# A change to a kernel

A Trainium2 kernel in raw Bass. Each change is traced through the code before it is run; then its result is given, and at the end why.

## The inputs

From the reference program:

~~~python
kernel_name = 'mk_gnn_resnorm_d2_gnn_r16_2f83c0'
~~~

The reference program's inputs, by name, type and shape:

~~~text
x: float32 [2500, 128]
src: int32 [82500]
dst: int32 [82500]
edge_attr_100: float32 [82500, 100]
edge_weight: float32 [82500]
L0_gnn_mlp_w1: float32 [6, 100, 128]
L0_gnn_mlp_b1: float32 [6, 128]
L0_gnn_mlp_w2: float32 [6, 128, 128]
L0_gnn_mlp_b2: float32 [6, 128]
L0_gnn_conv_w1: float32 [6, 128, 128]
L0_gnn_conv_w2: float32 [6, 128, 128]
L0_gnn_conv_b2: float32 [6, 128]
L0_gnn_lin_w: float32 [6, 128, 128]
L0_gnn_lin_b: float32 [6, 128]
L1_gnn_W1: float32 [3, 128, 128]
L1_gnn_b1: float32 [3, 128]
L1_gnn_W2: float32 [3, 128, 128]
L1_gnn_b2: float32 [3, 128]
L1_gnn_eps: float32 [3]
~~~

## The kernel

This version passes the check below. Parts that the changes do not touch are left out, as marked.

~~~python
import concourse.bass as bass
from concourse import mybir
from contextlib import ExitStack
import math
P = 128
N = 2500
E = 82500
F = 128
G = 100
L0 = 6
L1 = 3
TPG = 4
GE = TPG * P
M = 4
U = 24
J = U // M
NIT = 7
BLK = 125
BLOCKS = -(-N // BLK)
# ... lines 20 to 31 stand in the diff
BT = BG * TPG
NG = BG * L0 * NIT
EP = NG * GE
FAR = 4096
REC = 104
# ... lines 37 to 39 left out
COL_LOCAL, COL_DST, COL_CUT = 101, 102, 103
WIN, PWIN = 32, 128
KMAX = N // WIN + 1
CH = 512
NCH = -(-N // CH)
NP = NCH * CH
START_MAX = N
NCOL = N + WIN
# ... lines 48 to 59 stand in the diff
RANK_CHUNKS = [(b, min(b + RANK_BLOCKS, BLOCKS)) for b in range(0, BLOCKS, RANK_BLOCKS)]
# ... lines 61 to 64 left out
LN_EPS = 1e-5
EW_W1, EW_W2, EW_N = 0, F, 2 * F
ONES_ROW = 96
G1 = 112
NW_CW2, NW_LIN, NW_NEXT, NW_CB2, NW_LB, NW_N = 0, F, 2 * F, 3 * F, 3 * F + 1, 3 * F + 2
# ... lines 70 to 72 left out
def use_of(u):
    return u // M * (M - 1) + u % M - 1
def permuted(u):
    return u % M == 0
def gnn_program(nc, xT_d, srcc_d, dst_d, plan_d, ew_d, attr_d, rec_d, edge_w_d, b2_d, first_w_d, node_w_d, gin_w_d,
                ident_d, iota_d, out_d):
    f32, i32, bf16, i16 = mybir.dt.float32, mybir.dt.int32, mybir.dt.bfloat16, mybir.dt.int16
    ACT, ALU, AX = mybir.ActivationFunctionType, mybir.AluOpType, mybir.AxisListType
# ... lines 81 to 85 left out
    with ExitStack() as ctx:
        def sb(name, shape, dt=f32):
            return ctx.enter_context(nc.sbuf_tensor(name, shape, dt))
        def psum(name, n):
            return [ctx.enter_context(nc.psum_tensor(f"{name}{i}", [P, 512], f32)) for i in range(n)]
        def sem(name):
            return ctx.enter_context(nc.semaphore(name))
        def slot_sems(name, n=M):
            return [sem(f"{name}{i}") for i in range(n)]
        hT = sb("hT", [P, NP])
        aggT = sb("aggT", [P, AGG])
        ident_lane = sb("ident_lane", [P, P + 1])
        ident, lane = ident_lane[:, 0:P], ident_lane[:, P:P + 1]
        mean_mat = sb("mean_mat", [P, P])
# ... lines 100 to 104 left out
        early_now = sb("early_now", [P, NIT], i32)
        slack = sb("slack", [P, 1])
        sorted_dst = sb("sorted_dst", [P, 1])
# ... lines 108 to 113 stand in the diff
        eps1 = sb("eps1", [P, 1])
# ... lines 115 to 121 stand in the diff
        prel = sb("prel", [P, PT])
        pcut = sb("pcut", [P, PT])
# ... lines 124 to 130 stand in the diff
        span_i = sb("span_i", [P, 1], i32)
        span_s = sb("span_s", [P, 1], i32)
        passes = sb("passes", [P, 1], i32)
        counts = sb("counts", [P, NB + 1, NCOL], bf16)
        src_all = sb("src_all", [P, NG * TPG], i32)
# ... lines 136 to 139 left out
        TABLES, ALL = (4 * TPG + 5) * NG, (NB + 1) * NCOL // 2
# ... lines 141 to 143 left out
        rec, at = after(TABLES, RT * REC)
# ... lines 145 to 158 left out
        rec = rec.rearrange("p (t r) -> p t r", r=REC)
# ... lines 160 to 169 left out
        ones_mat = sb("ones_mat", [P, P], bf16)
# ... lines 171 to 176 left out
        most_edges = sb("most_edges", [P, NCH + 1])
        most_edges_i = sb("most_edges_i", [P, 1], i32)
        buffers = sb("buffers", [P, AS + 2, GE])
        attr = buffers[0:G1, 0:AS]
        select = buffers[:, AS:AS + 2]
        xT = buffers[:, 0:NCH, :].rearrange("p c n -> p (c n)")
# ... lines 183 to 185 left out
        src_f, block_f, limits = (spare[:, spare_at + i * RT:spare_at + i * RT + n] for i, n in
                                  enumerate((RT, RT, BLOCKS + 1)))
        tile_block = spare[:, 3 * GE + 64:3 * GE + 64 + PT]
        pends_all = spare[:, 5 * GE:5 * GE + 2 * PT]
        rows = sb("rows", [P, RS, GE])
        stage = rows[:, 0:NCH, :]
        plan = rows[:, NCH, 0:NG + NIT]
# ... lines 193 to 200 left out
        xc = sb("xc", [P, 2, GE])
        first_w = xc[:, 1, 0:F]
        ex_msg = sb("ex_msg", [P, 4, GE])
        ex, msg = ex_msg[:, 0:2, :], ex_msg[:, 2:4, :]
        stage_one, step_one = ex[:, 0, :], ex[:, 1, :]
        hid = sb("hid", [P, 3, GE])
        lg = msg
# ... lines 208 to 213 left out
        ps_h, ps_w, (ps_a, ps_g) = (psum(name, 2) for name in ("ps_h", "ps_w", "ps_a"))
        ps_turn = [ps_a, ps_g]
        ps_rank = ps_h + ps_w + ps_turn
# ... lines 217 to 222 stand in the diff
        ends_reduced, cosine_done, ready = sem("ends_reduced"), sem("cosine_done"), sem("ready")
        length_set, rec_in, perm_clear = sem("length_set"), sem("rec_in"), sem("perm_clear")
        buckets_set, rank_sum, rank_used = sem("buckets_set"), sem("rank_sum"), sem("rank_used")
        rec_set, scattered, pends_set, pends_reduced = (sem(s) for s in
# ... lines 227 to 236 left out
        attr_in, rows_in = slot_sems("attr_in", AS), slot_sems("rows_in", RS)
# ... lines 238 to 253 left out
        proj_done, proj_copied = sem("proj_done"), sem("proj_copied")
        n_prod1, n_clamp, n_exp, n_act, n_ssp, n_prod2 = (sem(s) for s in
            ("n_prod1", "n_clamp", "n_exp", "n_act", "n_ssp", "n_prod2"))
        turned, staged, rest_done = sem("turned"), sem("staged"), sem("rest_done")
# ... lines 258 to 265 stand in the diff
            ("each_idx", "each_rows", "each_hot", "each_agg", "each_add", "each_slice"))
        table_blocks = [bass.AP(tensor=t.tensor, offset=0, ap=[[F, P], [BLK * F, BLOCKS], [1, F]]) for t in table_d]
        table_rows = [t.rearrange("(c j p) f -> c p j f", j=CH // P, p=P) for t in table_d]
        def load_starts(engine, starts, first, most):
            return nc.values_load_multi_w_load_instructions(starts[0:1, bass.ds(first, TPG)], engines=(engine,),
                                                            min_val=0, max_val=most,
                                                            skip_runtime_bounds_check_because="clamped where written")[1]
        def load_start(engine, starts, at, most):
            return nc.values_load_multi_w_load_instructions(starts[0:1, bass.ds(at, 1)], engines=(engine,),
                                                            min_val=0, max_val=most,
                                                            skip_runtime_bounds_check_because="clamped where written")[1][0]
# ... lines 277 to 282 left out
            def did(self, op):
                op.then_inc(self.sem, 1)
                self.n += 1
            def sync(self):
                self.eng.wait_ge(self.sem, self.n)
        class Uses:
# ... lines 289 to 299 left out
            def value(self, u):
# ... lines 301 to 305 left out
            def wait_step(self, sem, u):
                self.eng.wait_ge(sem, self.reg(U, u + 1))
            def wait_permuted(self, sem, u):
                self.eng.wait_ge(sem, self.value(u))
            def wait_count(self, sem, j):
                self.eng.wait_ge(sem, self.reg(BG, j + 2))
            def wait_attr(self, u):
                self.eng.wait_ge(attr_in[u % AS], self.reg(J, u // M + 1, 16))
            def wait_select(self, u):
# ... lines 315 to 327 stand in the diff
            return min(CH, N - c * CH)
        def col(t, c):
            return t[:, c * CH:(c + 1) * CH]
        def load_early(eng, it, least=0):
            return eng.value_load(early_now[0:1, bass.ds(it, 1)], min_val=least, max_val=EARLY)
        def load_most_edges(eng):
            eng.wait_ge(counts_ready, 1)
# ... lines 335 to 421 left out
        def _(pool):
# ... lines 423 to 444 left out
            pool.partition_all_reduce(pends_all, pends, P, RMAX).then_inc(pends_reduced, 1)
            K = load_passes(pool)
            def gather(layer, half):
                pool.wait_ge(table_in, layer * (16 * NCH) + 16 * NCH)
                pool.sem_inc(gate, 1)
                with pool.Fori(0, K) as k:
                    for it in range(NIT):
                        uses = Uses(pool, layer * (K * NIT) + k * NIT + it)
                        for u in range(U):
# ... lines 454 to 463 stand in the diff
                                ).then_inc(rows_in[use % RS], 16)
            with pool.Fori(0, L0 // 2) as pair:
# ... lines 466 to 468 left out
            with pool.If(most > COUNT_MAX):
                with pool.Fori(0, L1) as g:
                    pool.wait_ge(table_in, g * (16 * NCH) + (L0 + 2) * (16 * NCH))
# ... lines 472 to 483 left out
        def _(pe):
# ... lines 485 to 488 left out
            def project(d, c, m, copied):
                pe.wait_ge(proj_copied, copied)
                for j in range(CH // P):
                    mm = pe.matmul(ps_t[d % 2][:, j * P:(j + 1) * P], hT[:, c * CH + j * P:c * CH + (j + 1) * P],
                                   m, start=True, stop=True)
                mm.then_inc(proj_done, 1)
# ... lines 495 to 565 left out
            def chunk_prod1(start, done):
                pe.wait_ge(proj_copied, done + (NCH + 1))
                pe.matmul(ps_t[0], node_w[:, NW_CW2:NW_CW2 + F], aggT[:, bass.ds(start, CH)],
                          start=True, stop=True).then_inc(n_prod1, 1)
# ... lines 570 to 579 left out
            def prime(layer):
# ... lines 581 to 583 left out
                for j in range(2):
                    for t in range(TPG):
                        mm = pe.matmul(ps_w[j][:, t * F:(t + 1) * F], ones_row[:, :], b2_row[:, :], start=(t == 0),
                                       stop=(t == TPG - 1), skip_group_check=True)
                mm.then_inc(primed, 1)
            def late_chunks(layer, first):
                pe.wait_ge(node_w_in, layer * 16 + 16)
                pe.wait_ge(add_done[(U - 1) % M], (layer + 1) * (K * (NIT * J)) + PRIME)
                for c in range(first, NCH + 2):
# ... lines 593 to 599 stand in the diff
                        pe.wait_ge(n_ssp, layer * NCH + d + 1)
                        if d >= first + 2:
                            pe.wait_ge(h_done, layer * NCH + d - 1)
                        pe.matmul(ps_w[d % 2][:, :], node_w[:, NW_LIN:NW_LIN + F], hid[:, d % 2, :],
                                  start=True, stop=True).then_inc(n_prod2, 1)
# ... lines 605 to 611 stand in the diff
                with pe.Fori(0, K) as k:
                    with pe.Fori(0, NIT) as it:
                        uses = Uses(pe, layer * (K * NIT) + k * NIT + it).ready(-1, -5)
                        early_step = load_early(pe, it)
                        for i in range(U):
# ... lines 617 to 635 left out
                            if i == 0:
                                with pe.If(early_step > 0):
                                    early = load_early(pe, it, 1)
# ... lines 639 to 645 stand in the diff
                    uses = Uses(pe, layer * (K * NIT) + k * NIT + (NIT - 1))
                    for i in range(U, U + 4):
                        if i - 2 < U:
                            second_product(uses, NIT - 1, i - 2, layer)
                        aggregate(uses, i - 4)
                with pe.If(load_early(pe, NIT - 1) > 0):
# ... lines 652 to 678 stand in the diff
                if c >= 2:
                    pe.wait_ge(n_act, (g + L0) * NCH + c - 1)
                pe.matmul(ps_h[c % 2][:, :], gin_w[:, GW_W1:GW_W1 + F], xc[:, c % 2, :],
                          start=True, stop=True).then_inc(n_prod1, 1)
            def gin_prod2(g, c):
                pe.wait_ge(n_act, (g + L0) * NCH + c + 1)
                if c >= 2:
                    pe.wait_ge(h_done, (g + L0) * NCH + c - 1)
                pe.matmul(ps_w[c % 2][:, :], gin_w[:, GW_W2:GW_W2 + F], hid[:, c % 2, :],
                          start=True, stop=True).then_inc(n_prod2, 1)
            def turn(g, c):
                if c >= 2 or not isinstance(g, int):
                    pe.wait_ge(staged, g * NCH + c - 1)
                for j in range(CH // P):
                    mm = pe.matmul(ps_turn[c % 2][:, j * P:(j + 1) * P], hT[:, c * CH + j * P:c * CH + (j + 1) * P],
# ... lines 694 to 726 left out
            with pe.Else():
# ... lines 728 to 731 left out
                with pe.Fori(0, L1) as g:
# ... lines 733 to 740 left out
                    for c in range(1, NCH + 1):
# ... lines 742 to 749 left out
                        if c < NCH:
                            sums(g, c, 2, range(NB // 2))
# ... lines 752 to 757 stand in the diff
                if c >= 2:
                    pe.wait_ge(out_copied, c - 1)
                for j in range(CH // P):
                    mm = pe.matmul(ps_t[c % 2][:, j * P:(j + 1) * P], hT[:, c * CH + j * P:c * CH + (j + 1) * P],
                                   ident[:, :], start=True, stop=True)
                mm.then_inc(out_prod, 1)
        @block.scalar
        def _(act):
            act.preload_act_table_set("natural_log_exp_and_others")
            act.sem_inc(proj_copied, 2)
            for s in log_done + seeded + [picked_done]:
                act.sem_inc(s, PRIME)
            def store(rows_of_chunk, c, copies, half):
                def to(table):
                    act.wait_ge(proj_copied, copies + 2)
# ... lines 773 to 781 left out
            def project(table, d, c, half):
                act.wait_ge(proj_done, table * NCH + d + 1)
                act.copy(stage[:, c, :], ps_t[d % 2]).then_inc(proj_copied, 1)
                store(stage[:, c, :], c, table * NCH + d + 1, half)
# ... lines 786 to 804 left out
            def chunk_store(c, done, half):
                act.wait_ge(proj_done, done + NCH)
                act.wait_ge(table_in, (done + (NCH - 1)) * 16)
                act.copy(stage_one, ps_t[0]).then_inc(proj_copied, 1)
                store(stage_one, c, done + NCH, half)
# ... lines 810 to 817 left out
            def late_chunks(layer, first, next_half):
                for c in range(first, NCH + 2):
                    if c < NCH:
                        act.wait_ge(n_clamp, layer * NCH + c + 1)
                        act.activation(xc[:, c % 2, :], xc[:, c % 2, :], ACT.Exp).then_inc(n_exp, 1)
                        act.wait_ge(n_exp, layer * NCH + c + 1)
# ... lines 824 to 830 stand in the diff
                act.wait_ge(primed, layer + 1)
                act.copy(seed_rows[:, :], ps_w[0][:, 0:F]).then_inc(seed_kept, 1)
                act.wait_ge(seed_kept, layer + 1)
                with act.Fori(0, K) as k:
                    with act.Fori(0, NIT) as it:
# ... lines 836 to 838 left out
                        for u in range(U):
# ... lines 840 to 842 left out
# ... lines 843 to 849 stand in the diff
                            act.activation(xc[:, u % 2, :], xc[:, u % 2, :], ACT.Ln, bias=half_col[:, :]
# ... lines 851 to 864 left out
                act.wait_ge(proj_done, layer * NCH + 2 * NCH)
                act.wait_ge(h_kept, layer * NCH + NCH + 1)
                act.dma_start(node_w[:, :], node_w_d[bass.ds(layer + 1, 1)].rearrange("a p t -> (a p) t")
                              ).then_inc(node_w_in, 16)
            act.wait_ge(table_in, (L0 + 1) * NCH * 16)
            def layer_norm(r):
                for c in range(NCH + 3):
                    if c < NCH:
# ... lines 873 to 879 stand in the diff
                        if d >= 2:
                            act.wait_ge(ln_done, r * NCH + d - 1)
                        act.activation(ex[:, d % 2, :], ps_w[d % 2][:, :], ACT.Ln, bias=eps_col[:, :]
                                       ).then_inc(ln_log, 1)
                        act.wait_ge(ln_log, r * NCH + d + 1)
                        act.activation(ex[:, d % 2, :], ex[:, d % 2, :], ACT.Exp, scale=-0.5).then_inc(ln_inv, 1)
                    if c >= 3 and r == 0:
                        act.wait_ge(ln_done, c - 2)
                        act.copy(col(xT, c - 3), col(hT, c - 3)).then_inc(ln_keep, 1)
# ... lines 889 to 911 left out
            with act.Else():
                for c in range(NCH - 1):
                    keep_turned(0, c)
                with act.Fori(0, L1) as g:
# ... lines 916 to 926 left out
                    for c in range(NCH + 1):
# ... lines 928 to 931 left out
                        if c < NCH:
# ... lines 933 to 935 left out
                            act.copy(aggT[:, c * CH:c * CH + nodes_in(c)], ps_t[c % 2][:, 0:nodes_in(c)]
                                     ).then_inc(agg_in, 1)
                    keep_turned(g + 1, NCH - 2)
            layer_norm(1)
            for c in range(NCH):
                act.wait_ge(out_prod, c + 1)
                act.copy(stage[:, c, :], ps_t[c % 2]).then_inc(out_copied, 1)
                act.wait_ge(out_copied, c + 1)
                full = min((N - c * CH) // P, CH // P)
                act.dma_start(out_d[c * CH:c * CH + full * P, :].rearrange("(j p) f -> p j f", p=P),
                              stage[:, c, 0:full * F].rearrange("p (j f) -> p j f", f=F)).then_inc(out_done, 16)
                rest = min(N - c * CH, CH) - full * P
# ... lines 948 to 952 left out
        def _(dve):
# ... lines 954 to 979 left out
            bucket3 = bucket.rearrange("p (b t) -> p b t", t=RT)
            total3 = total.rearrange("p (b t) -> p b t", t=RT)
# ... lines 982 to 988 stand in the diff
            steps.sync()
            dve.tensor_tensor(bucket3, above3[:, 0:BLOCKS, :], above3[:, 1:BLOCKS + 1, :], ALU.subtract
                              ).then_inc(buckets_set, 1)
            steps.did(dve.tensor_reduce(block_f, above3[:, 1:BLOCKS, :].rearrange("p b t -> p t b"), AX.X, ALU.add))
            dve.tensor_scalar(cut[:, :], len_raw, 0.0, CUTOFF, ALU.max, ALU.min).then_inc(length_set, 1)
# ... lines 994 to 1034 left out
            dve.tensor_copy(pos_i, pos_f).then_inc(rec_set, 1)
# ... lines 1036 to 1038 left out
            steps.did(dve.tensor_tensor(cut[:, :], cut[:, :], len_raw, ALU.mult))
# ... lines 1040 to 1048 stand in the diff
                                        tile_start[:, 1:BLOCKS].unsqueeze(1).broadcast_to(after_start), ALU.is_ge))
# ... lines 1050 to 1055 stand in the diff
            steps.did(dve.tensor_scalar(src_part, src_all[:, :], LOW - 1, None, ALU.bitwise_and))
# ... lines 1057 to 1094 left out
            dve.wait_ge(select_set, NP_GROUPS)
            steps.did(dve.tensor_scalar(pbase_f[:, :], dst_read, -1.0, float(FAR), ALU.mult, ALU.add))
            steps.sync()
            dve.scalar_tensor_tensor(out=pends[:, PT:2 * PT], in0=dst_read, scalar=0.0, in1=pbase_f[:, :],
# ... lines 1099 to 1112 stand in the diff
                                               in1=sorted_dst[:, :], op0=ALU.is_lt, op1=ALU.mult))
# ... lines 1114 to 1142 left out
            def add_window(uses, u, it):
                if permuted(u):
# ... lines 1145 to 1147 left out
                    for t in range(TPG):
                        window = aggT[:, bass.ds(starts[t], PWIN)]
                        if t:
                            uses.wait_part(t - 1, u)
# ... lines 1152 to 1158 stand in the diff
                    dve.tensor_tensor(window, window, ps_a[:, 0:WIN], ALU.add).then_inc(add_done[u % M], 1)
            def message(uses, turn, it, u):
# ... lines 1161 to 1168 left out
                dve.tensor_tensor(msg[:, u % 2, :], ps_w[u % 2][:, :], gathered, ALU.mult).then_inc(msg_done[u % M], 1)
                if u % M == 1:
                    weigh(uses, u)
            def clear_shift(layer):
                dve.memset(shift[:, :], 0.0).then_inc(shift_set, 1)
# ... lines 1174 to 1180 stand in the diff
                dve.tensor_scalar(pbase_i[:, PAD:PAD + PT], pbase_f[:, :], pshift[:, :], float(START_MAX), ALU.add,
                                  ALU.min).then_inc(win_set, 1)
                dve.tensor_scalar(shift[:, :], shift[:, :], float(WIN), None, ALU.add).then_inc(win_set, 1)
            def window_ready(turn):
                dve.wait_ge(win_set, turn * 6 + 6)
            def count_slices_now(b, n):
                rel_in, below, inside = (in_window[:, j, :] for j in range(3))
                dve.tensor_copy(rel_count[:, :], rel[:, bass.ds(b * BT, BT)]).then_inc(count_slices, 1)
# ... lines 1189 to 1200 left out
            def count_hot(uses, q, n):
# ... lines 1202 to 1208 left out
                dve.tensor_scalar(low_hot[:, q % 2, :], iota[:, 0:LOW], low_count[:, q:q + 1], None, ALU.is_equal)
# ... lines 1210 to 1223 stand in the diff
                dve.tensor_copy(pcut_now[:, :], pcut[:, bass.ds(pfirst, J * TPG)]).then_inc(slices_set, 1)
                dve.wait_ge(slices_set, n * 4 + 4)
            def chunk_clamp(done):
                dve.wait_ge(n_prod1, done)
                dve.tensor_scalar(step_one, ps_t[0], node_w[:, NW_CB2:NW_CB2 + 1], XCLAMP, ALU.add, ALU.min
                                  ).then_inc(n_clamp, 1)
            def chunk_ssp(done):
                dve.wait_ge(n_act, done)
                dve.scalar_tensor_tensor(out=step_one, in0=ps_t[0], scalar=cb2_ln2[:, :],
                                         in1=step_one, op0=ALU.add, op1=ALU.max).then_inc(n_ssp, 1)
            def chunk_h(start, done):
                dve.wait_ge(n_prod2, done)
                dve.wait_ge(h_kept, done)
                for out, signal in ((step_one, h_done), (hT[:, bass.ds(start, CH)], h_kept)):
                    dve.scalar_tensor_tensor(out=out, in0=ps_t[1], scalar=node_w[:, NW_LB:NW_LB + 1],
                                             in1=hT[:, bass.ds(start, CH)], op0=ALU.add, op1=ALU.add
                                             ).then_inc(signal, 1)
# ... lines 1241 to 1243 left out
            def late_chunks(layer, first):
                for c in range(first, NCH + 2):
# ... lines 1246 to 1249 left out
                    if first + 1 <= c <= NCH:
                        d = c - 1
                        dve.wait_ge(n_act, layer * NCH + d + 1)
                        dve.scalar_tensor_tensor(out=hid[:, d % 2, :], in0=ps_h[d % 2][:, :], scalar=cb2_ln2[:, :],
# ... lines 1254 to 1260 stand in the diff
                dve.sem_inc(h_kept, NCH - first)
            with dve.Fori(0, L0) as layer:
# ... lines 1263 to 1266 left out
                with dve.Fori(0, K) as k:
# ... lines 1268 to 1271 left out
                    with dve.Fori(0, NIT) as it:
# ... lines 1273 to 1278 left out
                        for i in range(U):
# ... lines 1280 to 1298 left out
                                    chunk_ssp(layer * NCH + load_early(dve, it, 1))
# ... lines 1300 to 1306 stand in the diff
                                count_slices_now(counted, n)
# ... lines 1308 to 1321 left out
                after_edges(layer)
# ... lines 1323 to 1363 stand in the diff
                dve.tensor_scalar(eps1[:, :], gin_w[:, GW_EPS:GW_EPS + 1], 1.0, None, ALU.add).then_inc(eps1_set, 1)
            def gin_z(g, c):
                dve.wait_ge(eps1_set, g + 1)
                dve.wait_ge(agg_in, g * NCH + c + 3)
                if c >= 2:
                    dve.wait_ge(n_prod1, (g + L0) * NCH + c - 1)
                dve.scalar_tensor_tensor(out=xc[:, c % 2, :], in0=col(hT, c), scalar=eps1[:, :],
                                         in1=col(aggT, c), op0=ALU.mult, op1=ALU.add).then_inc(z_done, 1)
# ... lines 1372 to 1376 left out
            with dve.If(most > COUNT_MAX):
                with dve.Fori(0, L1) as g:
                    set_eps1(g)
                    dve.memset(aggT[:, :], 0.0).then_inc(agg_clear, 1)
                    clear_shift(g + L0)
                    with dve.Fori(0, K) as k:
                        dve.wait_ge(eps1_set, g + 1)
                        dve.wait_ge(agg_clear, g + (L0 + 1))
                        dve.wait_ge(shift_set, g + (L0 + 1))
# ... lines 1386 to 1392 stand in the diff
                            dve.wait_ge(each_slice, n + 1)
# ... lines 1394 to 1405 left out
            with dve.Else():
                with dve.Fori(0, L1) as g:
                    for c in range(NCH + 1):
# ... lines 1409 to 1412 left out
                        if c >= 1:
                            dve.wait_ge(mid_done, g * NCH + c)
                            dve.tensor_tensor(col(lo, c - 1), stage[:, c - 1, :],
                                              col(mid, c - 1), ALU.subtract).then_inc(lo_done, 1)
                    set_eps1(g)
                    for c in range(NCH):
                        gin_z(g, c)
# ... lines 1420 to 1426 stand in the diff
           L1_gnn_W1, L1_gnn_b1, L1_gnn_W2, L1_gnn_b2, L1_gnn_eps):
    import numpy as np
# ... lines 1429 to 1432 left out
    def padded(a, n, value=0):
# ... lines 1434 to 1436 left out
    xT = np.ascontiguousarray(padded(arr(x), NP).T)
    src_c = by_column(padded(arr(src), EP))
    dst_c = by_column(padded(arr(dst), EP, N))
    ew_c = by_column(padded(arr(edge_weight), EP))
# ... lines 1441 to 1451 stand in the diff
    w1[:, ONES_ROW] = arr(L0_gnn_mlp_b1)
    w1[:, ONES_ROW + 1:G + 1] = arr(L0_gnn_mlp_w1)[:, ONES_ROW:]
    edge_w = np.concatenate([w1, arr(L0_gnn_mlp_w2)], axis=2)
    first_w = np.ascontiguousarray(arr(L0_gnn_conv_w1)[0])
    next_w = np.roll(arr(L0_gnn_conv_w1), -1, axis=0)
    edge_w = np.concatenate([edge_w, edge_w[:1]])
    b2_row = np.ascontiguousarray(arr(L0_gnn_mlp_b2)[:, None, :])
    b2_row = np.concatenate([b2_row, b2_row[:1]])
    node_w = np.concatenate([arr(L0_gnn_conv_w2), arr(L0_gnn_lin_w), next_w, arr(L0_gnn_conv_b2)[:, :, None],
                             arr(L0_gnn_lin_b)[:, :, None]], axis=2)
    node_w = np.concatenate([node_w, node_w[:1]])
# ... lines 1463 to 1465 left out
    ident = np.concatenate([np.eye(P, dtype=np.float32), np.arange(P, dtype=np.float32)[:, None]], axis=1)
# ... lines 1467 to 1477 left out
~~~

## The check

Each version is built for the chip and then run in the instruction-level simulator with its race detector on. The run must end, and the outputs must be finite and agree with the reference within bounds. A version can fail by a data race, a semaphore race, a deadlock, NaN or inf, wrong values, a read of memory that it has not written, or a refusal by the build. The simulator fills memory that was never written with NaN and refuses most reads of bytes that still belong to an earlier tile. The race detector takes semaphore waits and drains, with what follows from them, as order. Queue order serves between TensorE's matmuls and transposes, except in the row-tile case below; on another engine it does not order a compute instruction's write after an earlier compute instruction's read, whatever the distance. It also counts as data races, when nothing orders them, two engines on one PSUM bank and 32-partition quadrant, reads included; two matmuls from different row tiles of one tiling mode into one bank and quadrant; and two Pool instructions in which different Q7 cores both read or both write the same 16 partitions, the cores being counted from each operand's start partition. A wait on an engine's compute instruction covers its earlier compute instructions. Most reads of SBUF or PSUM bytes last written under another tensor's name are refused, padding included.

## Change 1, to the kernel above

~~~diff
--- before.py
+++ after.py
@@ -20,12 +20,9 @@
 NP_GROUPS = NIT * J
 NQ_GROUPS = NIT * J * (M - 1)
 REAL = -(-E // GE)
-FIRST = REAL - NQ_GROUPS
-RT, PT = FIRST * TPG, NP_GROUPS * TPG
+QT, PT = NQ_GROUPS * TPG, NP_GROUPS * TPG
+RT = -(-(E - QT * P) // (2 * P)) * 2
 assert RT + BLOCKS <= PT
-LAST_TILES = -(-(E - (REAL - 1) * GE) // P)
-LAST_USE = (REAL - FIRST - 1) - (NIT - 1) * J * (M - 1)
-assert LAST_USE == J * (M - 1) - 1
 AS, RS = M, 6
 assert J * (M - 1) % RS == 0
 BG = -(-REAL // (L0 * NIT))
@@ -48,12 +45,11 @@
 AGG = N + PWIN
 NB = NP // P
 PAD = 2 * TPG
+LEAD = M
 PRIME = 2
-ORDER = [2, 3, 0, 1, 4]
-EARLY_AT = [4, 6]
+EARLY_AT = [3, 5, 6]
 EARLY = len(EARLY_AT)
 ADD_LAG = 6
-EARLY_FROM = 2 * CH
 COUNT_MAX = 255
 LOW = P
 RANK_BLOCKS = 3
@@ -108,6 +104,7 @@
         edge_w = sb("edge_w", [P, EW_N])
         b2_row = sb("b2_row", [1, F])
         seed_rows = sb("seed_rows", [P, F])
+        centring = edge_w[:, 0:P]
         node_w = sb("node_w", [P, NW_N])
         cb2_ln2 = sb("cb2_ln2", [P, 1])
         gin_w = node_w[:, 0:GW_N]
@@ -115,7 +112,7 @@
         rel = sb("rel", [P, NG * TPG])
         cut = sb("cut", [P, NG * TPG])
         base_f = sb("base_f", [P, NG])
-        base_i = sb("base_i", [P, NG], i32)
+        base_i = sb("base_i", [P, LEAD + NG], i32)
         pbase_f = sb("pbase_f", [P, PT])
         pbase_i = sb("pbase_i", [P, PAD + PT], i32)
         block_i = sb("block_i", [P, PAD + PT], i32)
@@ -124,7 +121,6 @@
         shift = sb("shift", [P, 1])
         pshift = sb("pshift", [P, 1])
         pspan_max = sb("pspan_max", [P, 1])
-        pdst_max = sb("pdst_max", [P, 1])
         pspan_i = sb("pspan_i", [P, 1], i32)
         pspan_s = sb("pspan_s", [P, 1], i32)
         span_max = sb("span_max", [P, 1])
@@ -217,6 +213,7 @@
         ps_pair = ctx.enter_context(nc.psum_tensor("ps_pair", [P, 1024], f32))
         ps_t = [ps_pair[:, 0:512], ps_pair[:, 512:1024]]
         ps_c = ps_pair[:, 0:(NB + 1) * WIN]
+        ps_dev = [t[:, :] for t in ps_h] + ps_t
         dst_in, first_in, plan_in, consts_in, consts_set = (sem(s) for s in
             ("dst_in", "first_in", "plan_in", "consts_in", "consts_set"))
         pre, ends_set, bases_set = sem("pre"), sem("ends_set"), sem("bases_set")
@@ -258,8 +255,9 @@
         out_prod, out_copied = sem("out_prod"), sem("out_copied")
         x_in, h_kept = sem("x_in"), sem("h_kept")
         h_done, agg_clear, z_done = sem("h_done"), sem("agg_clear"), sem("z_done")
-        ln_sum, ln_mean, ln_dev, ln_sq, ln_var, ln_newton, ln_log, ln_inv, ln_done, ln_keep = (sem(s) for s in
-            ("ln_sum", "ln_mean", "ln_dev", "ln_sq", "ln_var", "ln_newton", "ln_log", "ln_inv", "ln_done", "ln_keep"))
+        centring_set = sem("centring_set")
+        ln_dev, ln_sq, ln_var, ln_newton, ln_log, ln_inv, ln_done, ln_keep = (sem(s) for s in
+            ("ln_dev", "ln_sq", "ln_var", "ln_newton", "ln_log", "ln_inv", "ln_done", "ln_keep"))
         out_done = sem("out_done")
         gate = sem("gate")
         each_idx, each_rows, each_hot, each_agg, each_add, each_slice = (sem(s) for s in
@@ -315,13 +313,8 @@
                 self.eng.wait_ge(select_in[u // M % 2], self.reg(J // 2, u // M // 2 + 1, 16))
         def wait_rows(eng, done, it, u):
             use = use_of(u)
-            skipped = 16 * (TPG - LAST_TILES) if use % RS == LAST_USE % RS else 0
             each = J * (M - 1) // RS * TPG * 16
-            value, landed = done * (NIT * each - skipped) + it * each, (use // RS + 1) * (TPG * 16)
-            if use == LAST_USE:
-                assert isinstance(it, int)
-                landed -= skipped
-            eng.wait_ge(rows_in[use % RS], eng.snap(value + landed))
+            eng.wait_ge(rows_in[use % RS], eng.snap((done * NIT + it) * each + (use // RS + 1) * (TPG * 16)))
         def tiles_at(i):
             return [q for q in range(BT) if COUNT_STEP[q] == i]
         def nodes_in(c):
@@ -454,10 +447,10 @@
                             if permuted(u):
                                 continue
                             use = use_of(u)
-                            g = FIRST + it * (J * (M - 1)) + use
+                            g = it * (J * (M - 1)) + use
                             uses.wait(msg_done, u - 2 * M)
                             pool.sem_inc(gate, 1)
-                            for t in range(TPG if g < REAL - 1 else LAST_TILES):
+                            for t in range(TPG):
                                 pool.indirect_dma_start(
                                     out=rows[:, use % RS, t * F:(t + 1) * F], out_offset=None, in_=table_d[half][:, :],
                                     in_offset=bass.IndirectOffsetOnAxis(ap=src_all[:, g * TPG + t:g * TPG + t + 1], axis=0),
@@ -593,7 +586,7 @@
                     if c < NCH:
                         if c >= first + 2:
                             pe.wait_ge(n_ssp, layer * NCH + c - 1)
-                        pe.matmul(ps_h[c % 2][:, :], node_w[:, NW_CW2:NW_CW2 + F], col(aggT, ORDER[c]),
+                        pe.matmul(ps_h[c % 2][:, :], node_w[:, NW_CW2:NW_CW2 + F], col(aggT, c),
                                   start=True, stop=True).then_inc(n_prod1, 1)
                     d = c - 1
                     if first <= d < NCH:
@@ -605,7 +598,7 @@
                     d = c - 2
                     if d >= first:
                         pe.wait_ge(h_done, layer * NCH + d + 1)
-                        project(d, ORDER[d], node_w[:, NW_NEXT:NW_NEXT + F], layer * NCH + NCH + d + 1)
+                        project(d, d, node_w[:, NW_NEXT:NW_NEXT + F], layer * NCH + NCH + d + 1)
             pe.wait_ge(early_set, 1)
             with pe.Fori(0, L0) as layer:
                 prime(layer)
@@ -639,7 +632,7 @@
                                     pe.wait_ge(node_w_in, layer * 16 + 16)
                                     uses.wait(add_done, -1 - ADD_LAG)
                                     uses.wait_count(count_added, -1)
-                                    chunk_prod1(pe.snap(early * CH + (EARLY_FROM - CH)), layer * NCH + early)
+                                    chunk_prod1(pe.snap(early * CH - CH), layer * NCH + early)
                             if i == 2:
                                 with pe.If(early_step > 0):
                                     chunk_prod2(layer * NCH + load_early(pe, it, 1))
@@ -652,27 +645,39 @@
                     late_chunks(layer, EARLY)
                 with pe.Else():
                     late_chunks(layer, 0)
-            def layer_norm(r):
-                for c in range(NCH + 1):
-                    if c < NCH:
-                        pe.wait_ge(ln_sum, r * NCH + c + 1)
-                        if c >= 2:
-                            pe.wait_ge(ln_dev, r * NCH + c - 1)
-                        pe.matmul(ps_h[c % 2][:, :], mean_mat[:, :], col(hT, c), start=True, stop=True
-                                  ).then_inc(ln_mean, 1)
-                    if c >= 1:
-                        d = c - 1
-                        pe.wait_ge(ln_sq, r * NCH + d + 1)
-                        if d >= 2:
-                            pe.wait_ge(ln_done, r * NCH + d - 1)
-                        pe.matmul(ps_w[d % 2][:, :], mean_mat[:, :], lg[:, d % 2, :], start=True, stop=True
-                                  ).then_inc(ln_var, 1)
-            pe.wait_ge(proj_copied, (L0 + 1) * NCH + 2)
-            for c in range(NCH):
+            def centre(r, c):
+                pe.wait_ge(h_done, (r * L1 + L0) * NCH - (NCH - 1 - c) * r)
+                if c >= len(ps_dev):
+                    pe.wait_ge(ln_done, r * NCH + c + 1 - len(ps_dev))
+                pe.matmul(ps_dev[c % len(ps_dev)], centring, col(hT, c), start=True, stop=False)
+                pe.matmul(ps_dev[c % len(ps_dev)], centring, col(xT, c), start=False, stop=True).then_inc(ln_dev, 1)
+            def variance(r, c):
+                pe.wait_ge(ln_sq, r * NCH + c + 1)
+                if r:
+                    pe.wait_ge(h_done, (r * L1 + L0) * NCH)
+                if c >= 2:
+                    pe.wait_ge(ln_done, r * NCH + c - 1)
+                pe.matmul(ps_w[c % 2][:, :], mean_mat[:, :], lg[:, c % 2, :], start=True, stop=True).then_inc(ln_var, 1)
+            def sum_counts(c):
                 if c >= 2:
                     pe.wait_ge(total_seen, c - 1)
-                pe.matmul(ps_t[c % 2][:, 0:nodes_in(c)], ones_mat[:, :], counts[:, NB, c * CH:c * CH + nodes_in(c)],
+                pe.matmul(ps_turn[c % 2][:, 0:nodes_in(c)], ones_mat[:, :], counts[:, NB, c * CH:c * CH + nodes_in(c)],
                           start=True, stop=True).then_inc(total_summed, 1)
+            def layer_norm(r):
+                centre(r, 0)
+                centre(r, 1)
+                if r == 0:
+                    sum_counts(0)
+                    sum_counts(1)
+                for c in range(NCH):
+                    variance(r, c)
+                    for n in ((2, 3), (4,))[c] if r == 0 and c < 2 else ():
+                        sum_counts(n)
+                    if c + 2 < NCH:
+                        centre(r, c + 2)
+            pe.wait_ge(x_in, 16)
+            pe.wait_ge(centring_set, 1)
+            pe.wait_ge(proj_copied, (L0 + 1) * NCH + 2)
             layer_norm(0)
             def gin_prod1(g, c):
                 pe.wait_ge(z_done, g * NCH + c + 1)
@@ -752,6 +757,7 @@
                             pe.wait_ge(h_done, (g + L0) * NCH + c)
                             turn(g + 1, c - 1)
                             sums(g, c, 2, range(NB // 2, NB))
+            pe.wait_ge(ln_keep, NCH)
             layer_norm(1)
             for c in range(NCH):
                 pe.wait_ge(ln_done, NCH + c + 1)
@@ -824,7 +830,7 @@
                         act.activation(lg[:, c % 2, :], xc[:, c % 2, :], ACT.Ln, bias=half_col[:, :], scale=0.5
                                        ).then_inc(n_act, 1)
                     if c >= first + 2:
-                        project(layer + 1, c - 2, ORDER[c - 2], next_half)
+                        project(layer + 1, c - 2, c - 2, next_half)
             act.wait_ge(early_set, 1)
             with act.Fori(0, L0) as layer:
                 next_half = act.snap((layer + 1) & 1)
@@ -843,7 +849,7 @@
                             if u == 3:
                                 with act.If(early_step > 0):
                                     early = load_early(act, it, 1)
-                                    chunk_store(act.snap(early + (EARLY_FROM // CH - 1)), layer * NCH + early, next_half)
+                                    chunk_store(act.snap(early - 1), layer * NCH + early, next_half)
                             uses.wait(mm1_done, u)
                             act.activation(xc[:, u % 2, :], ps_h[u % 2][:, :], ACT.Exp).then_inc(exp_done, 1)
                             uses.wait_step(exp_done, u)
@@ -873,7 +879,7 @@
                         act.wait_ge(ln_dev, r * NCH + c + 1)
                         if c >= 2:
                             act.wait_ge(ln_var, r * NCH + c - 1)
-                        act.activation(lg[:, c % 2, :], col(hT, c), ACT.Square).then_inc(ln_sq, 1)
+                        act.activation(lg[:, c % 2, :], ps_dev[c % len(ps_dev)], ACT.Square).then_inc(ln_sq, 1)
                     if 1 <= c <= NCH:
                         d = c - 1
                         act.wait_ge(ln_var, r * NCH + d + 1)
@@ -982,7 +988,7 @@
             running3 = running.rearrange("p (b t) -> p b t", t=RT)
             dve.tensor_scalar(limits, iota[:, 0:BLOCKS + 1], float(BLK), None, ALU.mult)
             dve.tensor_scalar(upper, iota[:, 0:P], lane, None, ALU.is_le)
-            steps.did(dve.tensor_copy(src_f, src_all[:, 0:RT]))
+            steps.did(dve.tensor_copy(src_f, src_all[:, QT:QT + RT]))
             steps.sync()
             steps.did(dve.tensor_tensor(above3, src_f.unsqueeze(1).broadcast_to([P, BLOCKS + 1, RT]),
                                         limits.unsqueeze(2).broadcast_to([P, BLOCKS + 1, RT]), ALU.is_ge))
@@ -1040,9 +1046,9 @@
             dve.wait_ge(rec_in, 16 * REC_LOADS)
             steps.did(dve.scalar_tensor_tensor(out=rec[:, :, COL_LOCAL], in0=block_f, scalar=-float(BLK), in1=src_f,
                                                op0=ALU.mult, op1=ALU.add))
-            steps.did(dve.tensor_scalar(rec[:, :, COL_DST], dst_f[:, 0:RT], 1.0, None, ALU.add))
-            steps.sync()
-            dve.tensor_copy(rec[:, :, COL_CUT], cut[:, 0:RT]).then_inc(rec_set, 1)
+            steps.did(dve.tensor_scalar(rec[:, :, COL_DST], dst_f[:, QT:QT + RT], 1.0, None, ALU.add))
+            steps.sync()
+            dve.tensor_copy(rec[:, :, COL_CUT], cut[:, QT:QT + RT]).then_inc(rec_set, 1)
             after_start = [P, PT, BLOCKS - 1]
             tile_after3 = tile_after.rearrange("p (t b) -> p t b", b=BLOCKS - 1)
             steps.did(dve.tensor_tensor(tile_after3, iota[:, 0:PT].unsqueeze(2).broadcast_to(after_start),
@@ -1050,6 +1056,7 @@
             steps.sync()
             dve.memset(block_i[:, 0:PAD], 0.0)
             dve.memset(pbase_i[:, 0:PAD], 0.0)
+            dve.memset(base_i[:, 0:LEAD], 0.0)
             steps.did(dve.tensor_reduce(tile_block, tile_after3, AX.X, ALU.add))
             steps.sync()
             steps.did(dve.tensor_scalar(block_i[:, PAD:PAD + PT], tile_block, float(F), None, ALU.mult))
@@ -1099,14 +1106,11 @@
                                      op0=ALU.is_gt, op1=ALU.mult).then_inc(pends_set, 1)
             dve.wait_ge(pends_reduced, 1)
             steps.did(dve.tensor_scalar(pbase_f[:, :], pends_all[:, PT:2 * PT], -1.0, float(FAR - 1), ALU.mult, ALU.add))
-            steps.did(dve.tensor_reduce(pdst_max[:, :], pends_all[:, 0:PT], AX.X, ALU.max))
             steps.did(dve.tensor_tensor(pends_all[:, PT:2 * PT], pends_all[:, 0:PT], pends_all[:, PT:2 * PT], ALU.add))
             steps.sync()
             steps.did(dve.scalar_tensor_tensor(out=prel[:, :], in0=dst_read, scalar=-1.0, in1=pbase_f[:, :],
                                                op0=ALU.add, op1=ALU.subtract))
             steps.did(dve.tensor_reduce(pspan_max[:, :], pends_all[:, PT:2 * PT], AX.X, ALU.max))
-            steps.did(dve.scalar_tensor_tensor(out=sorted_dst[:, :], in0=pdst_max[:, :], scalar=float(EARLY_FROM),
-                                               in1=sorted_dst[:, :], op0=ALU.is_le, op1=ALU.mult))
             steps.sync()
             steps.did(dve.tensor_scalar(pspan_i[:, :], pspan_max[:, :], -float(FAR), None, ALU.add))
             steps.did(dve.scalar_tensor_tensor(out=sorted_dst[:, :], in0=pspan_max[:, :], scalar=float(FAR + PWIN),
@@ -1152,7 +1156,7 @@
                         dve.tensor_tensor(window, window, ps_a[:, t * PWIN:(t + 1) * PWIN], ALU.add
                                           ).then_inc(part_added[t] if t < TPG - 1 else add_done[u % M], 1)
                 else:
-                    start = load_start(mybir.EngineType.DVE, base_i, it * (J * (M - 1)) + (use_of(u) + FIRST), START_MAX)
+                    start = load_start(mybir.EngineType.DVE, base_i, it * (J * (M - 1)) + (use_of(u) + LEAD), START_MAX)
                     window = aggT[:, bass.ds(start, WIN)]
                     uses.wait(agg_done, u)
                     uses.wait(add_done, u - 1)
@@ -1174,7 +1178,7 @@
             def window_starts(turn):
                 dve.tensor_scalar(win_now[:, :], iota[:, 0:WIN], shift[:, :], None, ALU.add).then_inc(win_set, 1)
                 dve.tensor_scalar(pshift[:, :], shift[:, :], float(PWIN // WIN), None, ALU.mult).then_inc(win_set, 1)
-                dve.tensor_scalar(base_i[:, :], base_f[:, :], shift[:, :], float(START_MAX), ALU.add, ALU.min
+                dve.tensor_scalar(base_i[:, LEAD:LEAD + NG], base_f[:, :], shift[:, :], float(START_MAX), ALU.add, ALU.min
                                   ).then_inc(win_set, 1)
                 dve.wait_ge(win_set, turn * 6 + 3)
                 dve.tensor_scalar(pwin_now[:, :], iota[:, 0:PWIN], pshift[:, :], None, ALU.add).then_inc(win_set, 1)
@@ -1210,14 +1214,14 @@
                 dve.tensor_scalar(pair_hot[:, q % 2, :], iota[:, 1:NB * WIN + 1], pair_count[:, q:q + 1], None,
                                   ALU.is_equal).then_inc(tile_hot[q % TPG], 1)
             def add_counts(uses, j, b):
-                start = load_start(mybir.EngineType.DVE, base_i, b * BG + j, START_MAX)
+                start = load_start(mybir.EngineType.DVE, base_i, b * BG + (j + LEAD), START_MAX)
                 window = counts[:, :, bass.ds(start, WIN)]
                 uses.wait_count(tile_counted[TPG - 1], j)
                 uses.wait_count(count_added, j - 1)
                 dve.tensor_tensor(window, window, ps_c.rearrange("p (b w) -> p b w", w=WIN), ALU.add
                                   ).then_inc(count_added, 1)
             def iteration_slices(it, n):
-                first, pfirst = it * ((U - J) * TPG) + RT, it * (J * TPG)
+                first, pfirst = it * ((U - J) * TPG), it * (J * TPG)
                 dve.tensor_copy(rel_now[:, :], rel[:, bass.ds(first, (U - J) * TPG)]).then_inc(slices_set, 1)
                 dve.tensor_copy(cut_now[:, :], cut[:, bass.ds(first, (U - J) * TPG)]).then_inc(slices_set, 1)
                 dve.tensor_copy(prel_now[:, :], prel[:, bass.ds(pfirst, J * TPG)]).then_inc(slices_set, 1)
@@ -1254,7 +1258,7 @@
                                                  in1=lg[:, d % 2, :], op0=ALU.add, op1=ALU.max).then_inc(n_ssp, 1)
                     if c >= first + 2:
                         d = c - 2
-                        h = col(hT, ORDER[d])
+                        h = col(hT, d)
                         dve.wait_ge(n_prod2, layer * NCH + d + 1)
                         dve.scalar_tensor_tensor(out=h, in0=ps_w[d % 2][:, :], scalar=node_w[:, NW_LB:NW_LB + 1], in1=h,
                                                  op0=ALU.add, op1=ALU.add).then_inc(h_done, 1)
@@ -1300,7 +1304,7 @@
                             if i == 2:
                                 with dve.If(early_step > 0):
                                     early = load_early(dve, it, 1)
-                                    chunk_h(dve.snap(early * CH + (EARLY_FROM - CH)), layer * NCH + early)
+                                    chunk_h(dve.snap(early * CH - CH), layer * NCH + early)
                                 window_ready(layer * K + k)
                                 uses.wait(msg_done, -1)
                                 iteration_slices(it, n)
@@ -1323,41 +1327,29 @@
                 with dve.If(layer < L0 - 1):
                     dve.memset(aggT[:, :], 0.0).then_inc(agg_clear, 1)
             def layer_norm(r):
-                for c in range(NCH + 2):
-                    if c == 0:
-                        dve.tensor_tensor(col(hT, 0), col(hT, 0), col(xT, 0), ALU.add).then_inc(ln_sum, 1)
-                    if c + 1 < NCH:
-                        dve.tensor_tensor(col(hT, c + 1), col(hT, c + 1), col(xT, c + 1), ALU.add).then_inc(ln_sum, 1)
-                    if c < NCH:
-                        dve.wait_ge(ln_mean, r * NCH + c + 1)
-                        dve.tensor_tensor(col(hT, c), col(hT, c), ps_h[c % 2][:, :], ALU.subtract
-                                          ).then_inc(ln_dev, 1)
-                    if c >= 2:
-                        d = c - 2
-                        dve.wait_ge(ln_inv, r * NCH + d + 1)
-                        y, v, step = ex[:, d % 2, :], ps_w[d % 2][:, :], xc[:, d % 2, :]
-                        for n, (out, in0, scalar, op, other) in enumerate((
-                                (step, v, LN_EPS, ALU.add, y),
-                                (step, step, -0.5, ALU.mult, y),
-                                (step, step, 1.5, ALU.add, y))):
-                            if n:
-                                dve.wait_ge(ln_newton, (r * NCH + d) * 3 + n)
-                            dve.scalar_tensor_tensor(out=out, in0=in0, scalar=scalar, in1=other, op0=op, op1=ALU.mult
-                                                     ).then_inc(ln_newton, 1)
-                        dve.wait_ge(ln_newton, (r * NCH + d) * 3 + 3)
-                        dve.tensor_tensor(col(hT, d), col(hT, d), step, ALU.mult).then_inc(ln_done, 1)
+                for d in range(NCH):
+                    dve.wait_ge(ln_inv, r * NCH + d + 1)
+                    y, v, step = ex[:, d % 2, :], ps_w[d % 2][:, :], xc[:, d % 2, :]
+                    for n, (out, in0, scalar, op, other) in enumerate((
+                            (step, v, LN_EPS, ALU.add, y),
+                            (step, step, -0.5, ALU.mult, y),
+                            (step, step, 1.5, ALU.add, y))):
+                        if n:
+                            dve.wait_ge(ln_newton, (r * NCH + d) * 3 + n)
+                        dve.scalar_tensor_tensor(out=out, in0=in0, scalar=scalar, in1=other, op0=op, op1=ALU.mult
+                                                 ).then_inc(ln_newton, 1)
+                    dve.wait_ge(ln_newton, (r * NCH + d) * 3 + 3)
+                    dve.tensor_tensor(col(hT, d), ps_dev[d % len(ps_dev)], step, ALU.mult).then_inc(ln_done, 1)
+            dve.tensor_tensor(centring, ident, mean_mat[:, :], ALU.subtract).then_inc(centring_set, 1)
             for c in range(NCH):
                 dve.wait_ge(total_summed, c + 1)
-                dve.tensor_reduce(most_edges[:, c:c + 1], ps_t[c % 2][:, 0:nodes_in(c)], AX.X, ALU.max
+                dve.tensor_reduce(most_edges[:, c:c + 1], ps_turn[c % 2][:, 0:nodes_in(c)], AX.X, ALU.max
                                   ).then_inc(total_seen, 1)
             dve.wait_ge(total_seen, NCH)
             steps.did(dve.tensor_reduce(most_edges[:, NCH:NCH + 1], most_edges[:, 0:NCH], AX.X, ALU.max))
             steps.sync()
             dve.tensor_scalar(most_edges_i[:, :], most_edges[:, NCH:NCH + 1], 1.0 / WIN, float(COUNT_MAX + 1), ALU.mult,
                               ALU.min).then_inc(counts_ready, 1)
-            dve.wait_ge(x_in, 16)
-            dve.wait_ge(h_kept, L0 * NCH + 1)
-            dve.wait_ge(proj_done, (L0 + 1) * NCH)
             layer_norm(0)
             def set_eps1(g):
                 dve.wait_ge(gin_w_in, g * 16 + 16)
@@ -1386,7 +1378,7 @@
                         window_starts((g + L0) * K + k)
                         with dve.Fori(0, EACH) as t:
                             n = dve.snap(g * (K * EACH) + k * EACH + t)
-                            start = dve.value_load(base_i[0:1, bass.ds(t >> 2, 1)], min_val=0, max_val=START_MAX)
+                            start = dve.value_load(base_i[0:1, bass.ds((t >> 2) + LEAD, 1)], min_val=0, max_val=START_MAX)
                             window_ready((g + L0) * K + k)
                             dve.wait_ge(each_add, n + 1)
                             dve.tensor_copy(each_rel[:, :], rel[:, bass.ds(t, 1)]).then_inc(each_slice, 1)
@@ -1420,7 +1412,6 @@
                         gin_h(g, c)
                     dve.wait_ge(h_done, (g + L0 + 1) * NCH)
                     dve.sem_inc(gin_w_free, 1)
-            dve.wait_ge(ln_keep, NCH)
             layer_norm(1)
 def kernel(x, src, dst, edge_attr_100, edge_weight, L0_gnn_mlp_w1, L0_gnn_mlp_b1, L0_gnn_mlp_w2, L0_gnn_mlp_b2,
            L0_gnn_conv_w1, L0_gnn_conv_w2, L0_gnn_conv_b2, L0_gnn_lin_w, L0_gnn_lin_b,
@@ -1441,11 +1432,11 @@
     attr = padded(arr(edge_attr_100), REAL * GE)
     attr = np.concatenate([attr[:, :ONES_ROW], np.ones((REAL * GE, 1), np.float32), attr[:, ONES_ROW:],
                            np.zeros((REAL * GE, G1 - G - 1), np.float32)], axis=1)
-    rec = np.ascontiguousarray(attr[:FIRST * GE, :REC].reshape(RT, P, REC).transpose(1, 0, 2))
-    attr = np.ascontiguousarray(attr[FIRST * GE:].reshape(REAL - FIRST, GE, G1).transpose(0, 2, 1))
+    rec = np.ascontiguousarray(attr[QT * P:(QT + RT) * P, :REC].reshape(RT, P, REC).transpose(1, 0, 2))
+    attr = np.ascontiguousarray(attr[:NQ_GROUPS * GE].reshape(NQ_GROUPS, GE, G1).transpose(0, 2, 1))
     plan = np.zeros((P, NG + NIT), np.float32)
     for c, it in enumerate(EARLY_AT):
-        plan[:, FIRST + it * (J * (M - 1)) + use_of(-ADD_LAG):NG] = EARLY_FROM + (c + 1) * CH
+        plan[:, it * (J * (M - 1)) + use_of(-ADD_LAG):NG] = (c + 1) * CH
         plan[:, NG + it] = c + 1
     w1 = np.zeros((L0, P, F), np.float32)
     w1[:, :ONES_ROW] = arr(L0_gnn_mlp_w1)[:, :ONES_ROW]
~~~

### Trace

1. The hunks in order.
   - Constants: `RT`, `QT`, `EARLY_AT` (three chunks) and `LEAD`. The permuted edges move to the tail.
   - `centring = edge_w[:, 0:P]` is a new view, and `base_i` gains `LEAD` columns. `pdst_max` goes.
   - `ps_dev` = `ps_h[0]`, `ps_h[1]`, `ps_t[0]`, `ps_t[1]`.
   - `centring_set` is added; `ln_sum` and `ln_mean` are dropped.
   - `wait_rows` and the gather lose their short last use.
   - `ORDER` and `EARLY_FROM` go, so chunks run in natural order.
   - PE layer norm becomes `centre`, `variance` and `sum_counts`, the last now in `ps_turn`. PE waits on `x_in` and `ln_keep`.
   - ACT squares `ps_dev`.
   - DVE slices at `QT`, clears the `base_i` lead, indexes with `LEAD`, and its layer norm reads `ps_dev`. Its waits on `x_in`, `h_kept`, `proj_done` and `ln_keep` go.
   - The host slices `attr`, `rec` and `plan` to match.

2. Shapes. `NP_GROUPS` = 42 and `NQ_GROUPS` = 126, so `QT` = 504 and `PT` = 168. `E - QT*P` = 82500 - 64512 = 17988; over 256 and rounded up this is 71, so `RT` = 142. `RT + BLOCKS` = 162 ≤ 168. `BG` = 4 and `NG` = 168, giving 672 tile columns; `QT + RT` = 646 fits. The host pads to 648 tiles, so `rec` takes 142 of them, ending at 646, and `attr` takes 126 groups. These agree.

3. Do padding edges in `rec` matter? 646*128 - 82500 = 188 edges have dst = 2500. `START_MAX` = 2500 and `AGG` = 2628, so a 128-wide window at 2500 ends exactly at the edge. Their sums land in columns at or beyond N. This closes.

4. Gather counts. `each` = 18 // 6 * 4 * 16 = 192 per slot per iteration. Every use now issues four gathers of 16, with three uses per slot, so 192. For `it` = 0 and use 0 the wait is 64; for use 17 it is 192. This closes.

5. `base_i` lead. `use_of(-5)` = -4, so index 0 is the lowest for a lag of five; a lag of six would give -1. The call to `add_window` is left out, so nothing is concluded. The lead is cleared by `dve.memset(base_i[:, 0:LEAD], 0.0)`.

6. Early chunks. Thresholds are 512, 1024 and 1536 from iterations 3, 5 and 6. The plan fills up to `NG`, so the tail edges must also lie above the threshold, or the flag falls back. `late_chunks(layer, EARLY)` handles chunks 3 and 4. The last `h_done` comes from chunk 4, and a wait on it covers DVE's earlier `h_kept` writes of `hT`. This closes.

7. `centring` lies in `edge_w`, which the host pads to `L0 + 1` layers. Is the last reload ordered before `dve.tensor_tensor(centring, ident, ...)`? The reload and its waits are left out, so this stays open.

8. Layer norm 0. `centre(0, 0)` waits for `h_done` 30, with `proj_copied` already met, so `ps_h` and `ps_t` are free. Both matmuls go to one bank, start then accumulate. PE runs centre 0, centre 1, sums 0 and 1, variance 0, sums 2 and 3, centre 2, variance 1, sum 4, centre 3, variance 2, centre 4. Variance 2 needs `ln_done` 1, which needs `ln_inv` 1 (from ACT's c = 1) and all five sums; all are issued before. No cycle.
   Centre 4 reuses `ps_dev[0]` and waits `ln_done` 4 + 1 - 4 = 1, the DVE read of chunk 0. This closes.

9. `turn` writes `ps_turn` after the sums. PE enters the branch through the counts load, which waits `counts_ready`, issued after `total_seen` 5. DVE rewrites `hT` chunk d only after `ln_inv`, hence after PE read it. ACT's `ln_keep` copy of chunk c-3 waits `ln_done`, after the centre matmul that read `xT`. These close.

10. Layer norm 1, entry. `centre(1, 0)` waits `h_done` for chunk 0 only, but PE has already issued `gin_prod2` for chunk 4, which waited `n_act`; `ps_h` has been consumed. `variance(1, c)` waits for all `h_done` before writing `ps_w`. This closes.

11. Layer norm 1, exit. The final loop transposes into `ps_t[c % 2]` after `pe.wait_ge(ln_done, NCH + c + 1)`; `out_copied` is waited only for `c >= 2`. Formerly layer norm did not use `ps_t`. Now `ps_t[0]` is `ps_dev[2]` and `ps_t[1]` is `ps_dev[3]`. DVE reads them in `dve.tensor_tensor(col(hT, d), ps_dev[d % len(ps_dev)], step, ALU.mult)` for d = 2 and d = 3. Are those reads finished?
   - Output c = 0 writes `ps_dev[2]` and waits `ln_done` 6. The chunk 2 read is signalled by `ln_done` 8. PE's preceding `variance(1, 4)` waits `NCH + 4 - 1` = 8, so this case is ordered.
   - Output c = 1 writes `ps_dev[3]` and waits `ln_done` 7. The chunk 3 read is signalled by 9. The strongest earlier PE wait is 8, from `variance(1, 4)`; `centre(1, 4)` asked only for 6. `ln_sq` 10 orders ACT's square, not DVE's multiply. Nothing reaches 9.

12. How does this fall in time? After `ln_done` 8 DVE still has three dependent Newton operations and the multiply for chunk 3. PE meanwhile issues four transposes for c = 0 and then writes `ps_dev[3]`. Output c = 1 does not wait for `out_copied` either. The write can precede the read, and no semaphore path orders the two. The PSUM page of the Trainium skill says that a TensorE write and a VectorE read of one bank and quadrant at once collide and are not arbitrated.

13. Weighing. The unordered pair in step 11 is in printed code, on a path that every run takes, so it ranks first. Step 7 could be a second race but rests on unseen lines. Wrong `hT` values for chunk 3 could follow, but the race would be reported before any comparison. The forecast is a data race on `ps_t[1]` between PE's transpose for output chunk 1 and DVE's last read of `ps_dev[3]` in `layer_norm(1)`.

Verdict before the run: it fails with a data race (chance of passing: 4 in 100).

### Result

The version failed with a data race.

~~~text
PsumBankConflict: PSUM bank conflict (core 0): DVE READ(ps_pair) and the earlier PE WRITE(ps_pair) both use PSUM bank 7, partitions 0-31, and nothing orders them: the earlier instruction is PE instruction #13743 and engine DVE is only synchronized with PE instructions through #13734.
Prior Instruction I-7294 :  PE Matmult out=[dt.float32@ps_pair_set+896:[[1024, 128], [1, 128]]] in=[dt.float32@ident_lane_set:[[129, 128], [1, 128]], dt.float32@hT_set+896:[[2560, 128], [1, 128]]] start_tensor_calc=True stop_tensor_calc=True tile_size=(128, 128) tile_position=(0, 0)  update:S[out_prod]++1
Current Instruction I-10641 : DVE TensorTensor wait:S[ln_newton]>=27 out=[dt.float32@hT_set+1536:[[2560, 128], [1, 512]]] in=[dt.float32@ps_pair_set+512:[[1024, 128], [1, 512]], dt.float32@xc_set+512:[[1024, 128], [1, 512]]] op=AluOpType.mult  update:S[ln_done]++1
~~~

## Trying a fix

Step 11 found this fault. DVE's `ln_newton` 27 is (5 + 3) * 3 + 3, chunk 3 reading `ps_pair` at 512, signalled by `ln_done` 9. PE's write at 896 from `hT` 896 is output chunk 1, fourth transpose, released at 7. It must wait for 9.

~~~diff
--- before.py
+++ after.py
@@ -761,5 +761,5 @@
             layer_norm(1)
             for c in range(NCH):
-                pe.wait_ge(ln_done, NCH + c + 1)
+                pe.wait_ge(ln_done, NCH + max(c + 1, 3 + c % 2))
                 if c >= 2:
                     pe.wait_ge(out_copied, c - 1)
~~~

The waits become 8, 9, 8, 9 and 10, covering both the output chunk and the last read of its bank. DVE's multiplies depend on no output transpose, so no cycle arises, and no semaphore count changes. Chunk 4 reads `ps_h[0]`, outside the output banks. What remains is the output comparison, which the race kept from running, and any later fault in the output loop; both look likely to hold. Chance of passing: 90 in 100.

The patched version passed the check.

The run confirms that the raised wait orders every output write after the last bank read, and the outputs agree; the patched version was not run on a chip. This cures the fault. The transposes of chunk 1 no longer overlap DVE's normalisation of chunk 3. For output 0 the new 8 only repeats the wait of `variance(1, 4)`. That wait also corrects "released at 7": 7 is the printed wait, but PE was already held to 8.

## Why change 1 failed

The deciding rule comes from the check's statement and the PSUM page of the Trainium skill: two engines on one bank and quadrant must be ordered. Before the change layer norm did not touch `ps_t`; its means went to `ps_h` and its variances to `ps_w`. That separation protected the same output loop. A chip could be harmed too: such a collision raises an error and spoils reads, and a late DVE read could take transposed data.

The trace in hindsight. The forecast was right. Step 11 decided it by comparing the strongest earlier PE wait with the count of the bank's last read, and step 12 gave the order that the message reports, with PE writing first. Steps 5 and 7 rested on left-out lines, the `add_window` call and the `edge_w` reload. The patched version keeps both, and its run reported nothing against them. Step 10 relied on the unseen call of `gin_prod2`.

To carry over. When a phase starts keeping live data in PSUM banks that the next phase also writes, compare each write's strongest wait with the count signalled by the last read of that same bank, slot by slot.
